# A change to a kernel

A Trainium2 kernel in raw Bass. Each change is traced through the code before it is run; then its result is given, and at the end why.

## The inputs

From the reference program:

~~~python
kernel_name = 'mk_conv_preact_d1_conv_nchw128_r4_14a504'
_drawn_inputs = setup_inputs
def setup_inputs(seed: int=0):
    np.random.seed(seed)
    _w = jnp.asarray
    def _rec_inputs():
        import jax
        import jax.numpy as jnp
        _gk = jax.random.key(seed)
        x = -0.0003957 + 1 * jax.random.normal(jax.random.fold_in(_gk, 1), (32, 32, 56, 56), jnp.float32)
        return x
    x = _rec_inputs()
    def _L0_conv_setup():
        import jax, jax.numpy as jnp
        import numpy as np
        DILATED_KS = (7, 7)
        SCALING = 1.0
        GROUPS = 1
        STRIDE = (1, 1)
        PADDING = (3, 3)
        def construct_kernel(weight, P):
            Hk, Wk = DILATED_KS
            lim_h, lim_w = (Hk // 2, Wk // 2)
            O, Cg, K = weight.shape
            ph = jnp.clip(P[0] * SCALING, -lim_h, lim_h) + lim_h
            pw = jnp.clip(P[1] * SCALING, -lim_w, lim_w) + lim_w
            ih = jnp.floor(ph).astype(jnp.int32)
            iw = jnp.floor(pw).astype(jnp.int32)
            rh = ph - ih
            rw = pw - iw
            cidx = jnp.broadcast_to(jnp.arange(Cg)[:, None], (Cg, K))
            kern = jnp.zeros((O, Cg, Hk, Wk), dtype=weight.dtype)
            corners = [(0, 0, (1 - rh) * (1 - rw)), (0, 1, (1 - rh) * rw), (1, 0, rh * (1 - rw)), (1, 1, rh * rw)]
            for di, dj, frac in corners:
                kern = kern.at[:, cidx, ih + di, iw + dj].add(weight * frac[None], mode='drop')
            return kern
        key = jax.random.key(seed)
        k1, k2, k3, k4 = jax.random.split(key, 4)
        x = jax.random.normal(k1, (32, 32, 56, 56), dtype=jnp.float32)
        weight = jax.random.normal(k2, (32, 32, 9), dtype=jnp.float32) * 0.05
        P = jax.random.normal(k3, (2, 32, 9), dtype=jnp.float32)
        bias = jax.random.normal(k4, (32,), dtype=jnp.float32) * 0.05
        return {'x': x, 'weight': weight, 'P': P, 'bias': bias}
    _L0_conv_all = _L0_conv_setup()
    _L0_conv_in = {k: v for k, v in _L0_conv_all.items() if k in ('weight', 'P', 'bias')}
    del _L0_conv_all
    return {'x': x, 'L0_conv_weight': _L0_conv_in['weight'], 'L0_conv_P': _L0_conv_in['P'], 'L0_conv_bias': _L0_conv_in['bias']}
def setup_inputs(seed=0):
    import zlib
    import numpy as np
    out = dict(_drawn_inputs(seed))
    spreads = {}
    factors = {}
    for name, (base, spread) in spreads.items():
        noise = np.random.default_rng([zlib.crc32(name.encode()), seed]).standard_normal(out[name].shape)
        drawn = base * np.exp(spread * noise) if base else spread * noise
        out[name] = jnp.asarray(drawn.astype(out[name].dtype))
    for name, factor in factors.items():
        out[name] = (out[name] * factor).astype(out[name].dtype)
    return out
~~~

## The kernel

This version passes the check below.

~~~python
import concourse.bass as bass
from concourse import mybir
from contextlib import ExitStack
BATCH, CH, SIDE = 32, 32, 56
TAPS = 7
POINTS = 9
GROUPS = 4
ROWS = SIDE // GROUPS
PER = 2
UNITS = BATCH // PER
PLANE = ROWS * SIDE
PAD = TAPS // 2
WPAD = 64
QW = SIDE // 4
QS = QW + 1
N = PER * ROWS * QW
SLOTS = ROWS + 1
XLINES = PER * SLOTS
HALF = 64
X_SCALE = 256.0
W_SCALE = 2048.0
EPS = 1e-5
RING = 4
WINDOW = (2, 1, 0, 3)
STREAMS = [(1, 1), (1, 0), (1, 2), (0, 1), (0, 0), (0, 2), (2, 1), (2, 0), (2, 2)]
NS = len(STREAMS)
BATCHES = [(0, 1), (1, 2), (3, 1), (4, 2), (6, 1), (7, 2)]
THIRDS = 3
DIFFS = 4
NORMS = 2
OUTS = 6
NEWTON = 5
DMA = 16
LOAD = PER * GROUPS * DMA
SHIFTS = GROUPS * DMA
CHUNKS = 3
CP = CH * CHUNKS
def build(nc, x, weight, P, bias, out):
    fp32 = mybir.dt.float32
    fp16 = mybir.dt.float16
    i32 = mybir.dt.int32
    ALU = mybir.AluOpType
    ACT = mybir.ActivationFunctionType
    AX = mybir.AxisListType
    ctx = ExitStack()
    with ctx:
        def sb(name, shape, dt):
            return ctx.enter_context(nc.sbuf_tensor(name, shape, dt))
        def ps(name, shape):
            return ctx.enter_context(nc.psum_tensor(name, shape, fp32))
        def sem(name):
            return ctx.enter_context(nc.semaphore(name))
        xraw = sb("xraw", [128, RING * PER, PLANE], fp32)
        junk = sb("junk", [128, 2, PER, PLANE], fp16)
        moments = sb("moments", [128, 2 * PER], fp32)
        ssq = moments[:, 0:PER]
        xsum = moments[:, PER:2 * PER]
        negmean = sb("negmean", [128, PER], fp32)
        var = sb("var", [128, PER], fp32)
        rinv = sb("rinv", [128, PER], fp32)
        rtmp = sb("rtmp", [128, PER], fp32)
        scale = sb("scale", [128, PER], fp32)
        offset = sb("offset", [128, PER], fp32)
        xn = sb("xn", [128, 2, 2, XLINES, WPAD // 2], fp32)
        d = sb("d", [128, 2, XLINES, WPAD // 2], fp32)
        e = sb("e", [128, 3, 2, XLINES, QS], fp32)
        xs = sb("xs", [128, 2, NS, 2, SLOTS, QS, PER], fp16)
        xb = sb("xb", [128, 2, NS, 2, SLOTS, QS, PER], fp16)
        eo = sb("eo", [128, N, 2], fp32)
        part = sb("part", [128, 2, N, 2], fp32)
        result = sb("result", [128, 2, PER * PLANE], fp32)
        wnat = sb("wnat", [CH, CH * POINTS], fp32)
        pts = sb("pts", [CP, 2, CHUNKS], fp32)
        offs = sb("offs", [CP, 24], fp32)
        hat = sb("hat", [CP, CHUNKS, 24], fp32)
        ident = sb("ident", [CH, CH], fp32)
        eye = sb("eye", [128, 128], fp32)
        fold = sb("fold", [128, 128], fp32)
        own = sb("own", [CP, CH], fp32)
        diag = sb("diag", [CP, CHUNKS, 16, CH], fp32)
        cols = sb("cols", [CP, CHUNKS, 8, CH], fp32)
        kern = sb("kern", [128, 4, 2, 2, HALF], fp32)
        sums4 = sb("sums4", [128, 5, 2, 2, HALF], fp32)
        w = sb("w", [128, 2, NS, 2, 2, HALF], fp16)
        wmax = sb("wmax", [CH, 1], fp32)
        srow = sb("srow", [1, 5], fp32)
        scales = sb("scales", [128, 3], fp32)
        biascol = sb("biascol", [128, 1], fp32)
        ones = sb("ones", [1, 128], fp32)
        unused = sb("unused", [1, 1], fp32)
        zeros = sb("zeros", [128, 512], fp16)
        ps_eo = ps("ps_eo", [128, 2, 512])
        ps_x = ps("ps_x", [128, 2, 512])
        ps_y = ps("ps_y", [128, 2, 512])
        ps_s = ps("ps_s", [128, 2, 512])
        STAT = 400
        var_ps = ps_eo[:, 0, STAT:STAT + PER]
        mean_ps = ps_eo[:, 0, STAT + PER:STAT + 2 * PER]
        x_loaded = [sem(f"x_loaded_{r}") for r in range(RING)]
        stored = [sem("stored_even"), sem("stored_odd")]
        weights_loaded = sem("weights_loaded")
        points_loaded = sem("points_loaded")
        bias_loaded = sem("bias_loaded")
        shifted = [[sem(f"shifted_{'even' if par == 0 else 'odd'}_{b}") for b in range(THIRDS)] for par in range(2)]
        sum_ready = sem("sum_ready")
        negmean_ready = sem("negmean_ready")
        ssq_ready = sem("ssq_ready")
        folded = sem("folded")
        var_ready = sem("var_ready")
        rinv_ready = sem("rinv_ready")
        newton = sem("newton")
        normalised = sem("normalised")
        last_group_normalised = sem("last_group_normalised")
        differenced = sem("differenced")
        hi_ready = sem("hi_ready")
        lo_ready = sem("lo_ready")
        conv_done = sem("conv_done")
        m11_passed = sem("m11_passed")
        eo_ready = sem("eo_ready")
        seeded = sem("seeded")
        combined = sem("combined")
        eye_built = sem("eye_built")
        own_built = sem("own_built")
        fold_built = sem("fold_built")
        offs_built = sem("offs_built")
        ones_built = sem("ones_built")
        ident_built = sem("ident_built")
        zeros_built = sem("zeros_built")
        xn_zeroed = sem("xn_zeroed")
        ends_zeroed = sem("ends_zeroed")
        edges_zeroed = sem("edges_zeroed")
        hats = sem("hats")
        diag_ready = sem("diag_ready")
        cols_ready = sem("cols_ready")
        weights_turned = sem("weights_turned")
        wmax_ready = sem("wmax_ready")
        wmax_row = sem("wmax_row")
        srow_step = sem("srow_step")
        scales_in_psum = sem("scales_in_psum")
        scales_ready = sem("scales_ready")
        kern_in_psum = sem("kern_in_psum")
        kern_ready = sem("kern_ready")
        filt_summed = sem("filt_summed")
        whi_ready = sem("whi_ready")
        wlo_ready = sem("wlo_ready")
        marked = sem("marked")
        block = ctx.enter_context(nc.Block())
        def image(r, m):
            return xraw[:, r * PER + m, :]
        def dram_rows(t, u, m, g):
            return t[bass.ds(u * PER + m, 1), :, GROUPS - 1 - g::GROUPS, :].rearrange("m c n w -> (m c) n w")
        def fetch(queue, u, r, m, g):
            queue.dma_start(image(r, m)[32 * g:32 * g + 32, :].rearrange("c (n w) -> c n w", w=SIDE),
                            dram_rows(x, u, m, g)).then_inc(x_loaded[r], DMA)
        def mean_fold(u):
            return 2 * u + 1
        def var_fold(u):
            return 2 * u + 2
        def put(queue, u, par, m, g):
            queue.dma_start(dram_rows(out, u, m, g),
                            result[32 * g:32 * g + 32, par, PLANE * m:PLANE * (m + 1)].rearrange(
                                "c (n w) -> c n w", w=SIDE)).then_inc(stored[par], DMA)
        def last_store(queue, first):
            queue.wait_ge(combined, OUTS * UNITS)
            for m in range(PER):
                for g in (first, first + 2):
                    put(queue, UNITS - 1, (UNITS - 1) % 2, m, g)
        def width(s):
            return QS - 1 if STREAMS[s] in ((1, 1), (1, 2), (2, 1), (2, 2)) else QS
        def stream(s, par, count):
            i, j = STREAMS[s]
            if j != 1:
                return e[:, i].rearrange("p s (m n) q -> p s m (n q)", m=PER)
            src = xn[:, par, 0] if i == 1 else d[:, i // 2]
            return src[:, :, 1:2 * width(s):2].rearrange("p (m n) q -> p m n q", m=PER)
        def halves(par, n, s, count):
            if count == 1:
                return xs[:, par, s, n, :, 0:width(s)].rearrange("p n q m -> p m n q")
            return xs[:, par, s:s + count, n].rearrange("p s n q m -> p s m (n q)")
        def both(ap, step):
            return bass.AP(tensor=ap.tensor, offset=ap.offset, ap=[ap.ap[0], [step, 2], *ap.ap[1:]])
        def bank(s):
            if s in (0, 3, 6):
                return ps_s[:, s // 6, 0:N]
            return {1: ps_eo, 4: ps_x, 7: ps_y}[s - (s % 3 == 2)][:, (s % 3) - 1, 0:N]
        def pair_of(t):
            return t[:, :, 0:N].rearrange("p k n -> p n k")
        def two_phases(flat, k):
            return flat.rearrange("p (n k) -> p n k", k=4)[:, :, k::2]
        SUMS = [((1, 2), 0, 1), ((3, 4), 3, 3)]
        PURE = [(0, 4), (1, 7)]
        def filters(n):
            if n == 0:
                return sums4[:, 4:5], slice(0, 1)
            if n == 1:
                return sums4[:, 0:2], slice(1, 3)
            if n == 2:
                return kern[:, 0::2], slice(4, 6)
            if n == 3:
                return sums4[:, 2:4], slice(3, 7, 3)
            return kern[:, 1::2], slice(7, 9)
        FILTER_STEPS = 5
        FILTER_OF = (1, 2, 2, 4, 3, 3, 4, 5, 5)
        def flat(ap):
            return ap.rearrange("p s a b c -> p s (a b c)")
        @block.sync
        def _(sp):
            def load(u, r, groups=range(GROUPS)):
                for m in range(PER):
                    for g in groups:
                        fetch(sp, u, r, m, g)
            def store(u, par):
                sp.wait_ge(combined, OUTS * u + OUTS)
                for m in range(PER):
                    for g in range(GROUPS):
                        put(sp, u, par, m, g)
            load(0, 0, (0, 1))
            load(1, 1)
            sp.dma_start(biascol[:, :], bias.rearrange("(a c b) -> a c b", a=1, b=1)
                         .broadcast_to([GROUPS, CH, 1])).then_inc(bias_loaded, DMA)
            load(2, 2)
            load(3, 3)
            with sp.Fori(0, UNITS // RING - 1) as it:
                for h in range(RING):
                    u = it * RING + h
                    sp.wait_ge(seeded, 2 * u + 2)
                    sp.wait_ge(last_group_normalised, NORMS * u + NORMS)
                    load(u + RING, h)
                    store(u, h % 2)
            for u in range(UNITS - RING, UNITS - 1):
                store(u, u % 2)
            last_store(sp, 0)
            for par in range(2):
                sp.wait_ge(stored[par], LOAD * (UNITS // 2))
        @block.scalar
        def _(act):
            for m in range(PER):
                for g in (2, 3):
                    fetch(act, 0, 0, m, g)
            act.wait_ge(ones_built, 1)
            act.activation(unused[:, :], ones[:, 0:1], ACT.Abs_reciprocal_sqrt)
            def sums(u, r, nth):
                act.wait_ge(x_loaded[r], LOAD * (nth + 1))
                if not isinstance(u, int) or u > 0:
                    act.wait_ge(folded, mean_fold(u - 1))
                for m in range(PER):
                    last = act.activation(junk[:, r % 2, m, :], image(r, m), ACT.Identity, accum_out=xsum[:, m:m + 1])
                last.then_inc(sum_ready, 1)
            def squares(u, r):
                act.wait_ge(negmean_ready, u + 1)
                if not isinstance(u, int) or u > 0:
                    act.wait_ge(folded, var_fold(u - 1))
                for m in range(PER):
                    last = act.activation(junk[:, r % 2, m, :], image(r, m), ACT.Square, bias=negmean[:, m:m + 1],
                                          accum_out=ssq[:, m:m + 1])
                last.then_inc(ssq_ready, 1)
            def root(u):
                act.wait_ge(var_ready, u + 1)
                act.activation(rinv[:, :], var[:, :], ACT.Abs_reciprocal_sqrt).then_inc(rinv_ready, 1)
            def normalise(u, r, first=False):
                act.wait_ge(newton, NEWTON * (u + 1))
                if not first:
                    act.wait_ge(differenced, DIFFS * (u - 1))
                    act.wait_ge(hi_ready, NS * (u - 1))
                    act.wait_ge(lo_ready, NS * (u - 1))
                for m in range(PER):
                    act.activation(xn[0:96, r % 2, :, SLOTS * m + 1:SLOTS * m + 1 + ROWS, 1:1 + SIDE // 2],
                                   image(r, m)[0:96, :].rearrange("p (n w k) -> p k n w", n=ROWS, k=2),
                                   ACT.Identity, bias=offset[0:96, m:m + 1],
                                   scale=scale[0:96, m:m + 1]).then_inc(normalised, 1)
            def high(u, par, s, count, first=False):
                if s == 0:
                    act.wait_ge(normalised, NORMS * (u + 1))
                    act.wait_ge(last_group_normalised, NORMS * (u + 1))
                else:
                    act.wait_ge(differenced, DIFFS * u + {1: 1, 3: 2, 4: 3, 6: 2, 7: 4}[s])
                if not first:
                    act.wait_ge(conv_done, NS * (u - 2) + s + count)
                act.activation(halves(par, 0, s, count), stream(s, par, count), ACT.Copy).then_inc(hi_ready, count)
            def middle(u, first=False):
                act.wait_ge(conv_done, NS * u + 1)
                if first:
                    act.wait_ge(marked, 3)
                else:
                    act.wait_ge(combined, OUTS * (u - 1) + 4)
                act.activation(bank(6), bank(0), ACT.Copy).then_inc(m11_passed, 1)
            def gather(u, first=False):
                act.wait_ge(conv_done, NS * u + 3)
                if not first:
                    act.wait_ge(combined, OUTS * (u - 1) + 4)
                act.activation(eo[:, :, :], pair_of(ps_eo), ACT.Identity, bias=biascol[:, 0:1],
                               scale=scales[:, 1:2]).then_inc(eo_ready, 1)
            def seed(u, r, k, first=False):
                if first:
                    act.wait_ge(marked, k + 1)
                else:
                    act.wait_ge(combined, OUTS * (u - 1) + (3, 6)[k])
                photo = xraw[:, PER * r:PER * (r + 1), :].rearrange("p m (n k) -> p m n k", k=4)[:, :, :, k::2]
                act.activation(pair_of((ps_x, ps_y)[k]).rearrange("p (n m) k -> p m n k", m=PER), photo,
                               ACT.Copy, scale=scales[:, 2:3]).then_inc(seeded, 1)
            def step(u, h, nth, nxt, stats, early, first=False, second=False):
                a = 1 - h % 2
                if nxt:
                    high(u + 1, a, *BATCHES[0], first=first)
                    high(u + 1, a, *BATCHES[1], first=first)
                middle(u, first)
                seed(u, h, 0, first)
                if stats and not first:
                    squares(u + 2, (h + 2) % RING)
                gather(u, first)
                if early and not first:
                    sums(u + 3, (h + 3) % RING, nth)
                if nxt:
                    high(u + 1, a, *BATCHES[2], first=first)
                    high(u + 1, a, *BATCHES[3], first=first)
                if first:
                    squares(2, 2)
                if nxt:
                    high(u + 1, a, *BATCHES[4], first=first)
                    high(u + 1, a, *BATCHES[5], first=first)
                if first:
                    sums(3, 3, nth)
                seed(u, h, 1, first)
                if stats:
                    root(u + 2)
                    normalise(u + 2, (h + 2) % RING)
            sums(0, 0, 0)
            squares(0, 0)
            root(0)
            act.wait_ge(xn_zeroed, 6)
            normalise(0, 0, first=True)
            def filter_high(n):
                act.wait_ge(filt_summed, (3, 1, 0, 2, 0)[n])
                act.wait_ge(kern_ready, 2)
                src, dst = filters(n)
                act.activation(flat(w[:, 0, dst]), flat(src), ACT.Copy).then_inc(whi_ready, 1)
            act.wait_ge(edges_zeroed, 2)
            high(0, 0, *BATCHES[0], first=True)
            filter_high(0)
            filter_high(1)
            high(0, 0, *BATCHES[1], first=True)
            sums(1, 1, 0)
            filter_high(2)
            filter_high(3)
            filter_high(4)
            for batch in BATCHES[2:]:
                high(0, 0, *batch, first=True)
            squares(1, 1)
            root(1)
            sums(2, 2, 0)
            normalise(1, 1, first=True)
            act.wait_ge(bias_loaded, DMA)
            for h in range(RING):
                step(h, h, (h + 3) // RING, True, True, True, first=h == 0)
            with act.Fori(1, UNITS // RING - 1) as it:
                for h in range(RING):
                    step(it * RING + h, h, it + (h + 3) // RING, True, True, True)
            for h in range(RING):
                u = UNITS - RING + h
                step(u, h, (u + 3) // RING, u + 1 < UNITS, u + 2 < UNITS, u + 3 < UNITS)
            last_store(act, 1)
        @block.vector
        def _(dve):
            def mean(u):
                dve.wait_ge(folded, mean_fold(u))
                dve.wait_ge(newton, NEWTON * u)
                dve.tensor_copy(negmean[:, :], mean_ps).then_inc(negmean_ready, 1)
            def spread(u):
                dve.wait_ge(folded, var_fold(u))
                dve.wait_ge(newton, NEWTON * u)
                dve.tensor_scalar(var[:, :], var_ps, -1.0, EPS, ALU.mult, ALU.add).then_inc(var_ready, 1)
            def less(o, x0, shift, x1):
                dve.tensor_tensor(o, both(x0, shift), both(x1, 0), ALU.subtract).then_inc(differenced, 1)
            def odd_differences(u, par):
                dve.wait_ge(normalised, NORMS * (u + 1))
                dve.wait_ge(last_group_normalised, NORMS * (u + 1))
                less(e[:, 1], xn[:, par, 0, :, 0:2 * QS:2], 2, xn[:, par, 0, :, 1:2 * QS:2])
            def differences(u, par):
                half = 2 * QS + 1
                dve.wait_ge(normalised, NORMS * (u + 1))
                dve.wait_ge(last_group_normalised, NORMS * (u + 1))
                even = xn[:, par, 1, :, 0:half]
                before = bass.AP(tensor=even.tensor, offset=even.offset - 1, ap=even.ap)
                less(d[:, :, :, 0:half], before, 1, xn[:, par, 0, :, 0:half])
            def second_differences(u, i):
                dve.wait_ge(differenced, DIFFS * u + 2)
                less(e[:, i], d[:, i // 2, :, 0:2 * QS:2], 2, d[:, i // 2, :, 1:2 * QS:2])
            def low(u, par, s, count):
                dve.wait_ge(hi_ready, NS * u + s + count)
                dve.tensor_tensor(halves(par, 1, s, count), stream(s, par, count), halves(par, 0, s, count),
                                  ALU.subtract).then_inc(lo_ready, count)
            def add(o, psum, x):
                dve.scalar_tensor_tensor(o, psum, scales[:, 1:2], x, ALU.mult, ALU.add).then_inc(combined, 1)
            def twice(ap):
                return ap.unsqueeze(2).broadcast_to([128, N, 2])
            def outs_1(u):
                dve.wait_ge(conv_done, NS * u + 4)
                dve.wait_ge(eo_ready, u + 1)
                add(part[:, 0], twice(bank(3)), eo[:, :, :])
            def outs_2(u, par, nth):
                dve.wait_ge(conv_done, NS * u + 6)
                dve.wait_ge(combined, OUTS * u + 1)
                dve.wait_ge(stored[par], LOAD * nth)
                for m in range(PER):
                    add(two_phases(result[:, par, PLANE * m:PLANE * (m + 1)], 0), pair_of(ps_x)[:, m::PER],
                        part[:, 0, m::PER])
            def outs_3(u):
                dve.wait_ge(conv_done, NS * u + 7)
                dve.wait_ge(eo_ready, u + 1)
                add(part[:, 1], twice(bank(6)), eo[:, :, :])
            def outs_4(u, par):
                dve.wait_ge(conv_done, NS * u + 9)
                dve.wait_ge(combined, OUTS * u + 4)
                for m in range(PER):
                    add(two_phases(result[:, par, PLANE * m:PLANE * (m + 1)], 1), pair_of(ps_y)[:, m::PER],
                        part[:, 1, m::PER])
            def step(u, h, nth, nxt, stats, early, first=False):
                a = 1 - h
                if nxt:
                    odd_differences(u + 1, a)
                    differences(u + 1, a)
                    low(u + 1, a, *BATCHES[0])
                    low(u + 1, a, *BATCHES[1])
                    second_differences(u + 1, 0)
                    second_differences(u + 1, 2)
                if first:
                    mean(2)
                if nxt:
                    low(u + 1, a, *BATCHES[2])
                outs_1(u)
                if stats and not first:
                    spread(u + 2)
                if nxt:
                    low(u + 1, a, *BATCHES[3])
                    low(u + 1, a, *BATCHES[4])
                outs_2(u, h, nth)
                if nxt:
                    low(u + 1, a, *BATCHES[5])
                if first:
                    spread(2)
                outs_3(u)
                if early:
                    mean(u + 3)
                outs_4(u, h)
            dve.memset(zeros[:, :], 0.0).then_inc(zeros_built, 1)
            for n in range(16):
                g, r, t = n % 4, n // 4 % 2, n // 8
                dve.memset(offs[:, n:n + 1], -float(4 * t + WINDOW[g] - 1 + r)).then_inc(offs_built, 1)
            dve.memset(ones[:, :], 1.0).then_inc(ones_built, 1)
            dve.memset(xn[:, :, :, :, 0:1], 0.0).then_inc(xn_zeroed, 1)
            dve.memset(xn[:, :, :, :, 1 + SIDE // 2:WPAD // 2], 0.0).then_inc(xn_zeroed, 1)
            for par in range(2):
                dve.memset(xn[:, par, :, ::SLOTS, 1:1 + SIDE // 2], 0.0).then_inc(xn_zeroed, 1)
                dve.memset(xn[96:128, par, :, ROWS::SLOTS, 1:1 + SIDE // 2], 0.0).then_inc(xn_zeroed, 1)
            dve.wait_ge(points_loaded, 2 * DMA)
            dve.tensor_scalar(pts[:, :, :], pts[:, :, :], -float(PAD), float(PAD), ALU.max, ALU.min).then_inc(hats, 1)
            dve.wait_ge(hats, 1)
            dve.wait_ge(offs_built, 16 + 8)
            for a, b, t in ((0, 16, 0), (16, 24, 1)):
                dve.scalar_tensor_tensor(hat[:, :, a:b], pts[:, t, :].unsqueeze(2).broadcast_to([CP, CHUNKS, b - a]),
                                         float(PAD), offs[:, a:b].unsqueeze(1).broadcast_to([CP, CHUNKS, b - a]),
                                         ALU.add, ALU.add).then_inc(hats, 1)
            dve.wait_ge(hats, 3)
            dve.scalar_tensor_tensor(hat[:, :, :], hat[:, :, :], -1.0, hat[:, :, :], ALU.mult, ALU.min
                                     ).then_inc(hats, 1)
            dve.wait_ge(hats, 4)
            dve.tensor_scalar(hat[:, :, :], hat[:, :, :], 1.0, 0.0, ALU.add, ALU.max).then_inc(hats, 1)
            dve.wait_ge(weights_loaded, DMA)
            dve.tensor_reduce(wmax[:, :], wnat[:, :], AX.X, ALU.max, apply_absolute_value=True
                              ).then_inc(wmax_ready, 1)
            dve.wait_ge(hats, 5)
            dve.wait_ge(own_built, 1 + CHUNKS)
            dve.wait_ge(weights_turned, 1)
            for k in range(CHUNKS):
                dve.tensor_tensor(diag[:, k], hat[:, k, 0:16].unsqueeze(2).broadcast_to([CP, 16, CH]),
                                  own[:, :].unsqueeze(1).broadcast_to([CP, 16, CH]), ALU.mult
                                  ).then_inc(diag_ready, 1)
                dve.tensor_tensor(cols[:, k], ps_s[0:CP, 0, CH * k:CH * k + CH].unsqueeze(1).broadcast_to([CP, 8, CH]),
                                  hat[:, k, 16:24].unsqueeze(2).broadcast_to([CP, 8, CH]), ALU.mult
                                  ).then_inc(cols_ready, 1)
            mean(0)
            dve.wait_ge(wmax_row, 1)
            dve.tensor_reduce(srow[:, 0:1], ps_s[0:1, 1, 0:CH], AX.X, ALU.max).then_inc(srow_step, 1)
            dve.wait_ge(srow_step, 1)
            dve.tensor_scalar(srow[:, 1:2], srow[:, 0:1], 2.0 ** -60, None, ALU.max).then_inc(srow_step, 1)
            dve.wait_ge(srow_step, 2)
            dve.tensor_scalar(srow[:, 0:1].bitcast(i32), srow[:, 1:2].bitcast(i32), 0x7F800000, None,
                              ALU.bitwise_and).then_inc(srow_step, 1)
            dve.wait_ge(srow_step, 3)
            dve.reciprocal(srow[:, 1:2], srow[:, 0:1]).then_inc(srow_step, 1)
            dve.wait_ge(srow_step, 4)
            dve.tensor_scalar(srow[:, 2:3], srow[:, 1:2], W_SCALE, None, ALU.mult).then_inc(srow_step, 1)
            dve.tensor_scalar(srow[:, 3:4], srow[:, 0:1], 1.0 / (W_SCALE * X_SCALE), None,
                              ALU.mult).then_inc(srow_step, 1)
            dve.tensor_scalar(srow[:, 4:5], srow[:, 1:2], W_SCALE * X_SCALE, None, ALU.mult).then_inc(srow_step, 1)
            dve.wait_ge(scales_in_psum, 1)
            dve.tensor_copy(scales[:, :], ps_s[:, 0, 128:131]).then_inc(scales_ready, 1)
            dve.wait_ge(scales_ready, 1)
            spread(0)
            for t, pair in enumerate((ps_x, ps_y)):
                dve.wait_ge(kern_in_psum, 2 * t + 2)
                dve.tensor_scalar(kern[:, :, :, t, :].rearrange("p j q (r o) -> p r (j q) o", r=2),
                                  pair[:, :, 0:256].rearrange("p r (v o) -> p r v o", o=CH),
                                  scales[:, 0:1], None, ALU.mult).then_inc(kern_ready, 1)
            def filter_sum(n, o, a, b):
                dve.tensor_tensor(flat(o), flat(a), flat(b), ALU.add).then_inc(filt_summed, 1)
            def filter_low(n):
                dve.wait_ge(whi_ready, n + 1)
                src, dst = filters(n)
                dve.tensor_tensor(flat(w[:, 1, dst]), flat(src), flat(w[:, 0, dst]), ALU.subtract
                                  ).then_inc(wlo_ready, 1)
            dve.wait_ge(kern_ready, 2)
            filter_sum(0, sums4[:, 0:2], kern[:, 0::2], kern[:, 1::2])
            filter_sum(1, sums4[:, 2:4], kern[:, 0:2], kern[:, 2:4])
            dve.wait_ge(filt_summed, 1)
            filter_sum(2, sums4[:, 4:5], sums4[:, 0:1], sums4[:, 1:2])
            odd_differences(0, 0)
            differences(0, 0)
            low(0, 0, *BATCHES[0])
            filter_low(0)
            low(0, 0, *BATCHES[1])
            filter_low(1)
            second_differences(0, 0)
            second_differences(0, 2)
            mean(1)
            for batch in BATCHES[2:4]:
                low(0, 0, *batch)
            for n in (2, 3, 4):
                filter_low(n)
            for batch in BATCHES[4:]:
                low(0, 0, *batch)
            spread(1)
            for u in range(2):
                step(u, u, 0, True, True, True, first=u == 0)
            with dve.Fori(1, UNITS // 2 - 2) as it:
                for h in range(2):
                    step(it * 2 + h, h, it, True, True, True)
            for h in range(4):
                u = UNITS - 4 + h
                step(u, u % 2, u // 2, u + 1 < UNITS, u + 2 < UNITS, u + 3 < UNITS)
        @block.gpsimd
        def _(pool):
            for t in range(2):
                pool.dma_start(pts[:, t, :], P[t:t + 1].rearrange("t c (a k) -> (t c a) k", a=CHUNKS)
                               ).then_inc(points_loaded, DMA)
            pool.dma_start(wnat[:, :], weight.rearrange("o c k -> o (c k)")).then_inc(weights_loaded, DMA)
            pool.memset(ident[:, :], 0.0).then_inc(ident_built, 1)
            pool.wait_ge(ident_built, 1)
            pool.affine_select(out=ident[:, :], in_=ident[:, :], compare_op=ALU.not_equal, fill=1.0,
                               base=0, pattern=[[-1, CH]], channel_multiplier=1).then_inc(ident_built, 1)
            for n in range(8):
                j, q = n // 2, n % 2
                pool.memset(offs[:, 16 + n:17 + n], -float(4 * q + j)).then_inc(offs_built, 1)
            pool.memset(own[:, :], 0.0).then_inc(own_built, 1)
            for n in range(CHUNKS):
                pool.wait_ge(own_built, n + 1)
                pool.affine_select(out=own[:, :], in_=own[:, :], compare_op=ALU.not_equal, fill=1.0,
                                   base=-n, pattern=[[-CHUNKS, CH]], channel_multiplier=1).then_inc(own_built, 1)
            pool.memset(eye[:, :], 0.0).then_inc(eye_built, 1)
            for n, k in enumerate(range(1 - GROUPS, GROUPS)):
                pool.wait_ge(eye_built, n + 1)
                pool.affine_select(out=eye[:, :], in_=eye[:, :], compare_op=ALU.not_equal, fill=1.0,
                                   base=32 * k, pattern=[[-1, 128]], channel_multiplier=1).then_inc(eye_built, 1)
            pool.wait_ge(eye_built, 2 * GROUPS)
            pool.tensor_scalar(fold[:, :], eye[:, :], -1.0 / (SIDE * SIDE), None, ALU.mult).then_inc(fold_built, 1)
            for par in range(2):
                pool.memset(xs[:, par, 0::6, :, :, QS - 1, :].rearrange("p s a n m -> p s (a n) m"), 0.0
                            ).then_inc(edges_zeroed, 1)
            for b in range(THIRDS):
                pool.memset(xb[:, :, 3 * b + 2, 1, SLOTS - 1], 0.0).then_inc(ends_zeroed, 1)
            def shift(u, par, b):
                pool.wait_ge(hi_ready, NS * u + 3 * b + 3)
                pool.wait_ge(lo_ready, NS * u + 3 * b + 3)
                line = QS * PER
                run = 3 * 2 * SLOTS * line
                src = xs[:, par, 3 * b:3 * b + 3].rearrange("p s a n q m -> p (s a n q m)")
                dst = xb[:, par, 3 * b:3 * b + 3].rearrange("p s a n q m -> p (s a n q m)")
                for g in (0, 2, 1, 3):
                    past, k = divmod(WINDOW[g] + 2, GROUPS)
                    f = WINDOW.index(k)
                    pool.dma_start(dst[32 * g:32 * g + 32, 0:run - line * past],
                                   src[32 * f:32 * f + 32, line * past:run]).then_inc(shifted[par][b], DMA)
            def newton_step(u):
                k = NEWTON * u
                pool.wait_ge(rinv_ready, u + 1)
                pool.tensor_tensor(rtmp[:, :], rinv[:, :], rinv[:, :], ALU.mult).then_inc(newton, 1)
                pool.wait_ge(newton, k + 1)
                pool.tensor_tensor(rtmp[:, :], rtmp[:, :], var[:, :], ALU.mult).then_inc(newton, 1)
                pool.wait_ge(newton, k + 2)
                pool.tensor_scalar(rtmp[:, :], rtmp[:, :], -0.5 * X_SCALE, 1.5 * X_SCALE,
                                   ALU.mult, ALU.add).then_inc(newton, 1)
                pool.wait_ge(newton, k + 3)
                if u:
                    pool.wait_ge(normalised, NORMS * u)
                    pool.wait_ge(last_group_normalised, NORMS * u)
                pool.tensor_tensor(scale[:, :], rtmp[:, :], rinv[:, :], ALU.mult).then_inc(newton, 1)
                pool.wait_ge(newton, k + 4)
                pool.wait_ge(negmean_ready, u + 1)
                pool.tensor_tensor(offset[:, :], scale[:, :], negmean[:, :], ALU.mult).then_inc(newton, 1)
            def normalise(u):
                newton_step(u)
                pool.wait_ge(newton, NEWTON * (u + 1))
                if u > 1:
                    pool.wait_ge(differenced, DIFFS * (u - 1))
                    pool.wait_ge(hi_ready, NS * (u - 1))
                    pool.wait_ge(lo_ready, NS * (u - 1))
                for m in range(PER):
                    pool.tensor_scalar(xn[96:128, u % 2, :, SLOTS * m:SLOTS * m + ROWS, 1:1 + SIDE // 2],
                                       image(u % RING, m)[96:128, :].rearrange("p (n w k) -> p k n w", n=ROWS, k=2),
                                       scale[96:128, m:m + 1], offset[96:128, m:m + 1], ALU.mult, ALU.add
                                       ).then_inc(last_group_normalised, 1)
            pool.wait_ge(ends_zeroed, THIRDS)
            pool.wait_ge(xn_zeroed, 6)
            normalise(0)
            for u in range(UNITS):
                shift(u, u % 2, 0)
                if u == 0:
                    shift(u, u % 2, 1)
                if u + 1 < UNITS:
                    normalise(u + 1)
                if u:
                    shift(u, u % 2, 1)
                shift(u, u % 2, 2)
        @block.tensor
        def _(pe):
            pe.wait_ge(zeros_built, 1)
            for n in range(8):
                pe.matmul(ps_y[:, n % 2, 0:N], zeros[:, 0:128], zeros[:, 0:N], start=True, stop=True)
            pe.wait_ge(weights_loaded, DMA)
            pe.wait_ge(ident_built, 2)
            by_point = wnat[:, :].rearrange("o (p k) -> o k p", k=CHUNKS)
            for k in range(CHUNKS):
                last = pe.matmul(ps_s[0:CP, 0, CH * k:CH * k + CH], by_point[:, k], ident[:, :], start=True, stop=True)
            last.then_inc(weights_turned, 1)
            pe.wait_ge(wmax_ready, 1)
            pe.matmul(ps_s[0:1, 1, 0:CH], wmax[:, :], ident[:, :], start=True, stop=True).then_inc(wmax_row, 1)
            def fold_columns(a, b):
                for p in (0, HALF):
                    last = pe.matmul(ps_eo[p:p + HALF, 0, STAT + a:STAT + b], fold[:, p:p + HALF], moments[:, a:b],
                                     start=True, stop=True)
                last.then_inc(folded, 1)
            def mean(u):
                pe.wait_ge(sum_ready, u + 1)
                pe.wait_ge(negmean_ready, u)
                if not isinstance(u, int) or u:
                    pe.wait_ge(var_ready, u)
                fold_columns(PER, 2 * PER)
            def variance(u):
                pe.wait_ge(ssq_ready, u + 1)
                pe.wait_ge(var_ready, u)
                fold_columns(0, PER)
            pe.wait_ge(ones_built, 1)
            for k in range(CHUNKS):
                pe.wait_ge(diag_ready, k + 1)
                pe.wait_ge(cols_ready, k + 1)
                if k == CHUNKS - 1:
                    pe.wait_ge(fold_built, 1)
                    pe.wait_ge(wmax_ready, 1)
                    mean(0)
                for n in range(4):
                    last = pe.matmul((ps_x, ps_y)[n // 2][:, n % 2, 0:256],
                                     diag[:, k, 4 * n:4 * n + 4, :].rearrange("p g c -> p (g c)"),
                                     cols[:, k].rearrange("p v o -> p (v o)"), start=k == 0, stop=k == CHUNKS - 1)
                    if k == CHUNKS - 1:
                        last.then_inc(kern_in_psum, 1)
            pe.wait_ge(srow_step, 7)
            pe.matmul(ps_s[:, 0, 128:131], ones[:, :], srow[:, 2:5], start=True, stop=True).then_inc(scales_in_psum, 1)
            variance(0)
            pe.wait_ge(kern_ready, 2)
            pe.wait_ge(scales_ready, 1)
            for t in (ps_x, ps_y):
                for k in range(2):
                    last = pe.matmul(t[:, k, 0:N], zeros[:, 0:128], zeros[:, 0:N], start=True, stop=True)
                last.then_inc(marked, 1)
            pe.wait_ge(srow_step, 1)
            pe.matmul(ps_s[:, 1, 0:N], zeros[:, 0:128], zeros[:, 0:N], start=True, stop=True).then_inc(marked, 1)
            mean(1)
            variance(1)
            def convolve(u, par, s, nth):
                i, j = STREAMS[s]
                pe.wait_ge(whi_ready, FILTER_OF[s])
                pe.wait_ge(lo_ready, NS * u + s + 1)
                into = bank(s).rearrange("p (n q) -> p n q", n=ROWS)
                order = [(n, q, t) for n in range(3) for q in range(2 if s < NS - 1 else 1) for t in range(2)]
                fresh = s < 3
                for c, (n, q, t) in enumerate(order):
                    if n == 2 and order[c - 1][0] == 1:
                        pe.wait_ge(wlo_ready, FILTER_OF[s])
                    wide = min(QW, width(s) - q)
                    for p, xs_or_xb in ((HALF, xs), (0, xb)):
                        if c == 0 and p == 0 and s % 3 == 0:
                            pe.wait_ge(shifted[par][s // 3], SHIFTS * (nth + 1))
                        moving = xs_or_xb[:, par, s, n % 2, t:t + ROWS, q:q + wide, :]
                        last = pe.matmul(into[p:p + HALF, :, 0:PER * wide], w[:, n // 2, s, q, t, :],
                                         moving.rearrange("p n q m -> p n (q m)"),
                                         start=fresh and c == 0, stop=c == len(order) - 1,
                                         skip_group_check=not fresh)
                last.then_inc(conv_done, 1)
            def step(u, par, nth, stats, early, first=False):
                for s in range(NS):
                    if s == 0 and not first:
                        pe.wait_ge(combined, OUTS * (u - 1) + 1)
                    if s == 1:
                        if not first:
                            pe.wait_ge(eo_ready, u)
                        pe.wait_ge(var_ready, u + 2 if stats else UNITS)
                        pe.wait_ge(negmean_ready, 2 if first else u + 3 if early else UNITS)
                    if s == 3:
                        pe.wait_ge(m11_passed, u + 1)
                    if s == 4 and first:
                        pe.wait_ge(eo_ready, 1)
                        mean(2)
                    if s == (7 if first else 5) and stats:
                        pe.wait_ge(eo_ready, u + 1)
                        variance(u + 2)
                    if s == (8 if first else 7) and early:
                        mean(u + 3)
                    if s == 4:
                        pe.wait_ge(seeded, 2 * u + 1)
                    if s == 7:
                        pe.wait_ge(seeded, 2 * u + 2)
                    convolve(u, par, s, nth)
            for u in range(2):
                step(u, u, 0, True, True, first=u == 0)
            with pe.Fori(1, UNITS // 2 - 2) as it:
                for h in range(2):
                    step(it * 2 + h, h, it, True, True)
            for h in range(4):
                u = UNITS - 4 + h
                step(u, u % 2, u // 2, u + 2 < UNITS, u + 3 < UNITS)
def kernel(**inputs):
    import numpy as np
    import concourse.bacc as bacc
    from concourse.bass_utils import run_bass_kernel_spmd
    nc = bacc.Bacc("TRN2", target_bir_lowering=False, num_devices=1)
    arrays, args = {}, []
    for name in ("x", "L0_conv_weight", "L0_conv_P", "L0_conv_bias"):
        a = np.ascontiguousarray(inputs[name])
        arrays[name] = a
        args.append(nc.dram_tensor(name, a.shape, mybir.dt.from_np(a.dtype), kind="ExternalInput").ap())
    args.append(nc.dram_tensor("out", (BATCH, CH, SIDE, SIDE), mybir.dt.float32, kind="ExternalOutput").ap())
    build(nc, *args)
    r = run_bass_kernel_spmd(nc, [arrays], core_ids=[0])
    return r.results[0]["out"]
~~~

## The check

Each version is built for the chip and then run in the instruction-level simulator with its race detector on. The run must end, and the outputs must be finite and agree with the reference within bounds. A version can fail by a data race, a semaphore race, a deadlock, NaN or inf, wrong values, a read of memory that it has not written, or a refusal by the build. The simulator fills memory that was never written with NaN and refuses most reads of bytes that still belong to an earlier tile.

## Change 1, to the kernel above

~~~diff
--- before.py
+++ after.py
@@ -317,12 +317,16 @@
                     squares(2, 2)
                 if nxt:
                     high(u + 1, a, *BATCHES[4], first=first)
+                if stats and not first:
+                    root(u + 2)
+                if nxt:
                     high(u + 1, a, *BATCHES[5], first=first)
                 if first:
                     sums(3, 3, nth)
                 seed(u, h, 1, first)
                 if stats:
-                    root(u + 2)
+                    if first:
+                        root(2)
                     normalise(u + 2, (h + 2) % RING)
             sums(0, 0, 0)
             squares(0, 0)
@@ -379,6 +383,8 @@
                 half = 2 * QS + 1
                 dve.wait_ge(normalised, NORMS * (u + 1))
                 dve.wait_ge(last_group_normalised, NORMS * (u + 1))
+                if not isinstance(u, int) or u:
+                    dve.wait_ge(lo_ready, NS * u)
                 even = xn[:, par, 1, :, 0:half]
                 before = bass.AP(tensor=even.tensor, offset=even.offset - 1, ap=even.ap)
                 less(d[:, :, :, 0:half], before, 1, xn[:, par, 0, :, 0:half])
@@ -419,6 +425,8 @@
                 if nxt:
                     odd_differences(u + 1, a)
                     differences(u + 1, a)
+                if not isinstance(u, int) or u:
+                    outs_4(u - 1, a)
                     low(u + 1, a, *BATCHES[0])
                     low(u + 1, a, *BATCHES[1])
                     second_differences(u + 1, 0)
@@ -441,7 +449,6 @@
                 outs_3(u)
                 if early:
                     mean(u + 3)
-                outs_4(u, h)
             dve.memset(zeros[:, :], 0.0).then_inc(zeros_built, 1)
             for n in range(16):
                 g, r, t = n % 4, n // 4 % 2, n // 8
@@ -538,6 +545,7 @@
             for h in range(4):
                 u = UNITS - 4 + h
                 step(u, u % 2, u // 2, u + 1 < UNITS, u + 2 < UNITS, u + 3 < UNITS)
+            outs_4(UNITS - 1, 1)
         @block.gpsimd
         def _(pool):
             for t in range(2):
~~~

### Trace

1. The diff, hunk by hunk.
 - Scalar `step`: for non-first units `root(u + 2)` moves between `BATCHES[4]` and `BATCHES[5]`. It touches `rinv`, `var_ready`, `rinv_ready`. The first unit keeps `root(2)` after `seed(u, h, 1, first)`.
 - Vector `differences`: adds a wait on `lo_ready` for `NS * u` when u is non-zero or a loop value.
 - Vector `step`, top: inserts `if not isinstance(u, int) or u:` with `outs_4(u - 1, a)` ahead of the two `low` calls and the two `second_differences`.
 - Vector `step`, end: drops `outs_4(u, h)`.
 - Vector tail: adds `outs_4(UNITS - 1, 1)`.

2. Is the added `lo_ready` wait met at its first use? For `differences(1, 1)` it needs 9. The prologue issues `low(0, 0, ...)` over all six batches, counts 1+2+1+2+1+2 = 9, before `step(0, ...)` on the same queue. Those lows depend on `hi_ready` 9, which the scalar prologue supplies. The wait is met.

3. Which statements does the new `if` own? The inserted header stands at the indentation of `if nxt:`, and the unchanged lines `low(u + 1, a, *BATCHES[0])`, `low(u + 1, a, *BATCHES[1])`, `second_differences(u + 1, 0)`, `second_differences(u + 1, 2)` follow at the deeper level. They have therefore left `if nxt:` and belong to the new condition. For u = 0 the condition is false, since 0 is an int and falsy. For u = 15 it is true although `nxt` is false.

4. Vector trip u = 0, h = 0, a = 1. Issued: `odd_differences(1, 1)` and `differences(1, 1)`, then `mean(2)`, `low(1, 1, 3, 1)`, `outs_1(0)`, `low(1, 1, 4, 2)` and so on. `differenced` is 4 after unit 0 (one per `less`, four calls), then 5 and 6. No other line increments it until `step(1, ...)`.

5. Scalar trip u = 0. `high(1, 1, 0, 1)` waits on `normalised` and `last_group_normalised` only; `hi_ready` becomes 10. `high(1, 1, 1, 2)` waits `differenced` 5, giving 12. `middle(0)` waits `conv_done` 1 and `marked` 3; `seed(0, 0, 0)` waits `marked` 1; `gather(0)` waits `conv_done` 3. Then `high(1, 1, 3, 1)` waits `differenced` 4 + 2 = 6, which is met, giving 13. Next `high(1, 1, 4, 2)` waits `differenced` 4 + 3 = 7. Only `second_differences(1, 0)` would have raised 6 to 7, and step 3 showed it is skipped.

6. Can the vector queue get past this to raise the count later? `mean(2)` needs `folded` 5, sent by the tensor queue at s = 4 after `eo_ready` 1, which `gather` supplies. `low(1, 1, 3, 1)` waits `hi_ready` 9 + 4 = 13, met. `outs_1(0)` waits `conv_done` 4 and `eo_ready` 1, both reachable. `low(1, 1, 4, 2)` waits `hi_ready` 9 + 6 = 15, but the scalar queue is held at 13. The next increments of `differenced` come in `step(1, ...)`, behind this wait. The scalar queue waits for 7 and the vector queue waits for 15: a closed cycle.

7. Does some other fault show before the cycle? `low(1, 1, 3, 1)` raises `lo_ready` to 10, the value `convolve(1, 1, 0, ...)` waits for, although `xs[:, 1, 0, 1]` was never written. A read of that slice would be a read of unwritten bytes. The tensor queue, however, in unit 0 meets at s = 7 `variance(2)`, which waits `ssq_ready` 3. `squares(2, 2)` stands after the blocked `high(1, 1, 4, 2)` on the scalar queue. So the tensor queue stops in unit 0 and never reads that slice.

8. Could the pool queue ship the unwritten slice to `xb`? `shift(1, 1, 0)` waits `lo_ready` 9 + 3 = 12; the count stands at 10. It stays blocked, so no read of unwritten bytes comes from there.

9. Remaining places. The moved `root(u + 2)` and the deferred `outs_4` first act at u = 1, which is never reached. At u = 15 the lows for unit 16 would wait for `hi_ready` beyond 144, which no scalar line provides: a second stall of the same kind. All added operands are existing ones, so nothing new is offered for the build to refuse.

10. Weighing: the cycle in steps 5 and 6 rests on fixed counts and holds on every schedule. The premature `lo_ready` value is masked by it. The forecast is a hang in unit 0, with the scalar queue waiting on `differenced` 7 and the vector queue on `hi_ready` 15.

Verdict before the run: it deadlocks (chance of passing: 2 in 100).

### Result

The version deadlocked.

~~~text
DeadlockException: Deadlock detected!
simulate(): machine quiescent with 5 timeline(s) still parked — deadlock:
  Core 0: ACT waits for DVE, DVE waits for ACT.
  The program has branches, so an instruction said to be still to come may never run.
  Core 0: ACT is stuck at I-607 (EventSemaphore, just before kernel.py:279): differenced (Sem124) is 6 and must be >= 7. DVE I-1429 (TensorTensor, kernel.py:377) would add 1, but comes 15 instructions after I-1407, where DVE is stuck; 25 more instructions would add to it.
  Core 0: DVE is stuck at I-1407 (EventSemaphore, just before kernel.py:396): hi_ready (Sem125) is 13 and must be >= 15. ACT I-608 (Activation, kernel.py:279) would add 2, but comes 1 instruction after I-607, where ACT is stuck; 62 more instructions would add to it.
  Core 0: SP is stuck at I-93 (EventSemaphore, just before kernel.py:153): seeded (Sem130) is 1 and must be >= 2. ACT I-622 (Activation, kernel.py:299) would add 1, but comes 11 instructions after I-607, where ACT is stuck; 22 more instructions would add to it.
  Core 0: PL is stuck at I-1933 (DMACopy, kernel.py:589): lo_ready (Sem126) is 10 and must be >= 12. DVE I-1408 (TensorTensor, kernel.py:396) would add 2, but comes 1 instruction after I-1407, where DVE is stuck; 40 more instructions would add to it.
  Core 0: PE is stuck at I-2737 (EventSemaphore, just before kernel.py:647): ssq_ready (Sem117) is 2 and must be >= 3. ACT I-612 (Activation, kernel.py:254) would add 1, but comes 4 instructions after I-607, where ACT is stuck; 9 more instructions would add to it.
~~~

## Trying a fix

Steps 3, 5 and 6 already found it: ACT's `differenced` 6 against 7 and DVE's `hi_ready` 13 against 15 come from four calls that left `if nxt:`. The repair restores that guard after `outs_4(u - 1, a)`, which also removes step 9's unit-16 calls.

~~~diff
--- before.py
+++ after.py
@@ -428,4 +428,5 @@
                 if not isinstance(u, int) or u:
                     outs_4(u - 1, a)
+                if nxt:
                     low(u + 1, a, *BATCHES[0])
                     low(u + 1, a, *BATCHES[1])
~~~

Unit 0 issues both second differences again, so `differenced` reaches 8 and ACT passes 7; unit 15 issues no lows. The deferred `outs_4` runs for the first time: it keeps `combined` in order and stays ahead of the seeds that need it. The `lo_ready` wait protects `d` and `e`, and the earlier `root` needs only earlier ACT work. The chief risk is a hazard formerly covered by the old place of `outs_4`. Chance of passing: 90 in 100.

The patched version passed the check.

The run confirms that the restored guard cures the fault and that the deferred `outs_4` and the earlier `root` stand together; neither was run alone, and the patched version was not run on a chip. Nothing of the change is given up. Two claims of the forecast are too wide: `root` also waits for `var_ready` from the vector queue, and the `lo_ready` wait comes after `odd_differences` has written `e[:, 1]`, so it covers `d`, `e[:, 0]` and `e[:, 2]`.

## Why change 1 failed

The deciding rule comes from the code: each queue runs in order, and a wait needs its count. Before the change both `second_differences` calls stood under `if nxt:`, so the vector queue's `step` issued them for every unit whose streams the scalar queue's `step` splits with `high`, and ahead of the `low` calls for `BATCHES[2]` to `BATCHES[5]`. A chip would hang as well, as the Trainium skill's page "Debugging Trainium Hangs" lists unsatisfiable semaphore waits as a cause; not run on a chip.

The trace in hindsight. The forecast was right. Step 3 decided it by reading the indentation, and steps 4 to 6, which hold, carried the counts. One detail of step 7 is too broad: the last column of `xs[:, 1, 0, 1]` had been zeroed by the pool queue's `edges_zeroed` memset, and only the other columns, which `convolve` reads, were never written. The step's conclusion stands.

The result settles step 7's stop of the tensor queue and step 8's stop of the pool queue. The early `lo_ready` increment of step 7 did run, but a read of the unwritten slice and the unit 16 lows of step 9 (`hi_ready` above 9 × 16 = 144) were not reached; the patched version has neither, because the four lines stand under `if nxt:` again.

To carry over. When a change inserts an `if` inside an existing block of a queue's step, list which unchanged lines the new header now owns, and recount, for every trip on which the old and the new condition differ (here the first and the last), every semaphore that those lines increment or wait on.
